# A change to a kernel

A Trainium2 kernel in raw Bass. Each change is traced through the code before it is run; then its result is given, and at the end why.

## The inputs

From the reference program:

~~~python
kernel_name = 'mk_prb_d1_jaxref_r8_5cb91b'
~~~

The reference program's inputs, by name, type and shape:

~~~text
L0_attn_x: float32 [16, 256, 128]
L0_attn_Wq: float32 [128, 128]
L0_attn_bq: float32 [128]
L0_attn_Wk: float32 [128, 128]
L0_attn_bk: float32 [128]
L0_attn_Wv: float32 [128, 128]
L0_attn_bv: float32 [128]
L0_attn_Wo: float32 [128, 128]
L0_attn_bo: float32 [128]
L0_attn_rel_k: float32 [257, 8]
L0_attn_rel_v: float32 [257, 8]
L0_ffn_W1: float32 [512, 128]
L0_ffn_b1: float32 [512]
L0_ffn_W2: float32 [128, 512]
L0_ffn_b2: float32 [128]
~~~

## The kernel

This version passes the check below. Parts that the changes do not touch are left out, as marked.

~~~python
import math
from contextlib import ExitStack
import numpy as np
import concourse.bass as bass
from concourse import mybir
F32 = mybir.dt.float32
F16 = mybir.dt.float16
BF16 = mybir.dt.bfloat16
U32 = mybir.dt.uint32
ALU = mybir.AluOpType
ACT = mybir.ActivationFunctionType
X_AXIS = mybir.AxisListType.X
B, S, D = 16, 256, 128
# ... lines 14 to 17 left out
FF = 4 * D
P = 128
TOK = B * S
KH = S // P
FT = FF // P
# ... lines 23 to 25 left out
QN = 32
# ... lines 27 to 30 left out
COLS = H * QN
CH = 4
NCH = TOK // (CH * P)
# ... lines 34 to 46 left out
def wait(eng, sem, value):
    if isinstance(value, int) and value <= 0:
        return
    eng.wait_ge(sem, value)
def layer_kernel(nc, x, wqT, bq, wkT, bk, wvT, bv, woT, bo, rel_kT, rel_v, w1T, b1, w2T, b2, out):
    ctx = ExitStack()
    with ctx:
        def sb(name, shape, dt):
            return ctx.enter_context(nc.sbuf_tensor(name, shape, dt))
        def sem(name):
            return ctx.enter_context(nc.semaphore(name))
        q_dram = nc.dram_tensor("q_dram", (2, D, TOK), F16, kind="Internal").ap()
        qr_dram = nc.dram_tensor("qr_dram", (2, D, TOK), F16, kind="Internal").ap()
# ... lines 60 to 62 left out
        identf = sb("identf", [P, P], F32)
        identb = sb("identb", [P, P], BF16)
        negid = sb("negid", [P, P], BF16)
        hmask = sb("hmask", [P, HH], F32)
        kst = sb("kst", [KR, G, TOK], F16)
        e4 = sb("e4", [KR, EW], F16)
        qbd = sb("qbd", [KR, 2, G, HH, 8 * QN], F16)
        qrel = sb("qrel", [KR, H, J, 8 * Q0], F16)
        by_q_room = sb("by_q_room", [P, 4 * Q0 * H * J * 2], F16)
        qrel_by_q = by_q_room[0:KR, :].rearrange("p (x q m y) -> p x q m y", x=4, q=Q0, y=2)
        v_sb = sb("v_sb", [P, TOK // P, G, VC], F16)
        gv = sb("gv", [P, NU, RC], F16)
        attT = sb("attT", [P, B, S], F32)
        xr = sb("xr", [P, BG, S, HD], F32)
        big = sb("big", [P, 2 * 8 * KH * COLS], F32)
        probs = big[:, :].bitcast(F16).rearrange("p (s x k b c) -> p s x k b c", s=2, x=2, b=8, k=KH)
        at = [0]
        def carve(shape, dt=F32):
            n = int(np.prod(shape)) * (2 if dt == F16 else 4) // 4
# ... lines 82 to 84 left out
            if dt == F16:
                v = v.bitcast(F16)
            if len(shape) == 1:
                return v
            names = " ".join("abcd"[:len(shape)])
            return v.rearrange(f"p ({names}) -> p {names}", **{c: n for c, n in zip("abcd", shape)})
        x_sb = carve([TOK // P, D])
        xn = carve([2, CH, D])
        xT = carve([2, CH * P])
        hid = carve([2, FT, CH * P], F16)
        q_hi, q_lo = carve([TOK], F16), carve([TOK], F16)
        k_hi, k_lo = carve([TOK], F16), carve([TOK], F16)
        p32 = sb("p32", [P, 2, KH, COLS], F32)
        p32_flat = p32[:, :, :, :].rearrange("p s k c -> p (s k c)")
        w1_sb = p32_flat[:, 0:2 * FF].rearrange("p (w n) -> p w n", w=2)
        eraw = p32_flat[0:KR, 2 * FF:2 * FF + EW]
        gvraw = attT[:, :, :].rearrange("p b s -> p (b s)")[:, 0:NU * HD].rearrange("p (u d) -> p u d", d=HD)
        xr_flat = xr[:, :, :, :].rearrange("p b s d -> p (b s d)")
        place = [0]
        def in_xr(n, dt=F32):
            words = n * (2 if dt == F16 else 4) // 4
            piece = xr_flat[:, place[0]:place[0] + words]
            place[0] += words
            return piece.bitcast(F16) if dt == F16 else piece
# ... lines 109 to 115 stand in the diff
        wo_sb = in_xr(D)
        wv_by_d = in_xr(D)
        place[0] = 0
# ... lines 119 to 125 stand in the diff
        wthr = sb("wthr", [P, 4], F32)
        wneg_flat = attT[:, :, :].rearrange("p b s -> p (b s)")[:, NU * HD:NU * HD + 2 * FF]
        wneg = wneg_flat.rearrange("p (w n) -> p w n", w=2)
        q_rooms = (by_q_room[:, 0:4 * FF], wneg_flat.bitcast(F16), p32_flat[:, 0:2 * FF].bitcast(F16))
        q_nat = [q_rooms[r].rearrange("p (s n b q) -> p s n b q", s=2, n=NQB, b=4) for r in (0, 1, 2, 1)]
        vare = sb("vare", [P, 2, CH], F32)
        rstd = sb("rstd", [P, 2, CH], F32)
        shift = sb("shift", [P, 2, CH], F32)
        neghalf = sb("neghalf", [P, 2 * CH], F32)
        s0 = sb("s0", [P, COLS], BF16)
        mx = sb("mx", [P, COLS], BF16)
        mcol = sb("mcol", [P, 2, G], BF16)
        own = sb("own", [P, 2, D], F32)
        obd_flat = own[:, :, :].rearrange("p s n -> p (s n)")
        stats = obd_flat[:, 0:2 * CH * 6].rearrange("p (s t n) -> p s t n", s=2, t=CH)
        mv = obd_flat[:, 2 * CH * 6:2 * CH * 9].rearrange("p (s t n) -> p s t n", s=2, t=CH)
        ps_s = ctx.enter_context(nc.psum_tensor("ps_s", [P, 2, KH, COLS], F32))
        ps_t = ctx.enter_context(nc.psum_tensor("ps_t", [P, 512], F32))
        ps_o = ctx.enter_context(nc.psum_tensor("ps_o", [P, 512], F32))
        ps_r = ctx.enter_context(nc.psum_tensor("ps_r", [P, 512], F32))
        ps_y = ctx.enter_context(nc.psum_tensor("ps_y", [P, 512], F32))
        q_out = [sem(f"q_out{i}") for i in range(BG)]
        nat_out = [sem(f"nat_out{i}") for i in range(2)]
        q_in = [sem(f"q_in{i}") for i in range(BG)]
# ... lines 150 to 170 left out
def stack_keys(eng, v, i, signal):
    cols = bass.ds(i * (2 * CH * P), 2 * CH * P)
# ... lines 173 to 175 left out
def save_rest(eng, v, i, signal):
    own = bass.ds(i * (2 * CH), 2 * CH)
# ... lines 178 to 187 left out
def down_part(nc, v, bank, fs, hid_used):
    for f in fs:
        for t in range(CH):
            for x in range(2):
                ins = nc.tensor.matmul(bank[:, P * t:P * t + P], v["hid"][:, x, f, P * t:P * t + P],
                                       v["w16"][:, 1, P * f:P * f + P], start=(f == 0 and x == 0 and t == 0),
                                       stop=False, skip_group_check=True)
        if hid_used is not None:
            ins.then_inc(hid_used, 1)
def add_bias(nc, v, bank, which):
    return nc.tensor.matmul(bank.rearrange("p (t n) -> p t n", t=CH), v["pick"][0:64, :],
                            v["bhl"][0:64, which, :].rearrange("p (o n) -> p o n", o=1).to_broadcast([64, CH, D]),
                            start=False, stop=True, skip_group_check=True)
def key_low(nc, v, c):
    own = slice(CH * P * c, CH * P * c + CH * P)
    return nc.vector.scalar_tensor_tensor(out=v["k_lo"][:, own], in0=v["ps_r"][:, :], scalar=v["bcol"][:, 1:2],
                                          in1=v["k_hi"][:, own], op0=ALU.add, op1=ALU.subtract)
def value_parts(v, c):
    own = v["v_sb"][:, CH * c:CH * c + CH, :, :]
    return v["ps_y"][:, :].rearrange("p (t g e) -> p t g e", t=CH, g=G), own[:, :, :, 0:VD], own[:, :, :, VD:VC]
def pair_words(v, x, q, n):
    src = v["qrel"][:, :, :, :].rearrange("p h j c -> p (h j c)").bitcast(U32).rearrange("p (m x q) -> p x q m", m=H * J, x=4)
    dst = v["by_q_room"][0:KR, :].bitcast(U32).rearrange("p (x q m) -> p x q m", x=4, q=Q0)
    return src[:, x, q:q + n, :], dst[:, x, q:q + n, :]
def half_pair(nc, v, x, half):
    src, dst = pair_words(v, x, Q0 // 2 * half, Q0 // 2)
    nc.gpsimd.tensor_copy(dst, src).then_inc(v["by_q_ready"], 1)
def build_first(nc, v):
# ... lines 216 to 222 stand in the diff
    wqkv, bvb, bobb, bo2b, onesf, bcol = v["wqkv"], v["bvb"], v["bobb"], v["bo2b"], v["onesf"], v["bcol"]
    wthr, wneg = v["wthr"], v["wneg"]
    w1_sb, wabs, wdiv, rcol = v["w1_sb"], v["wabs"], v["wdiv"], v["rcol"]
    stats, mv, vare, rstd, shift, neghalf = v["stats"], v["mv"], v["vare"], v["rstd"], v["shift"], v["neghalf"]
# ... lines 227 to 232 stand in the diff
    with ctx:
        def sem(name):
            return ctx.enter_context(nc.semaphore(name))
        w_in, b_in, row_in, ff_in, pad_in = sem("w_in"), sem("b_in"), sem("row_in"), sem("ff_in"), sem("pad_in")
        x_in = [sem(f"x_in{i}") for i in range(4)]
        relv_out, gv_in, pads_ready, e_in = sem("relv_out"), sem("gv_in"), sem("pads_ready"), sem("e_in")
        ones_ready, ident_ready, zero_ready = sem("ones_ready"), sem("ident_ready"), sem("zero_ready")
        dve_step, zero_q = sem("dve_step"), sem("zero_q")
        wabs_ready, gamma_ready = sem("wabs_ready"), sem("gamma_ready")
        w1_ready, w2_ready, wv_ready = sem("w1_ready"), sem("w2_ready"), sem("wv_ready")
        var_ready, power_ready, rstd_ready, xn_ready = sem("var_ready"), sem("power_ready"), sem("rstd_ready"), sem("xn_ready")
        xnT_ready, xT_ready = sem("xnT_ready"), sem("xT_ready")
# ... lines 245 to 252 stand in the diff
        x_t = x.rearrange("b (h p) d -> p (b h) d", p=P)
        def tiles(c, n=CH):
            return slice(c * n, c * n + n)
        def third(j):
            return slice(NU // 3 * j, NU // 3 * j + NU // 3)
        def natural(t):
            return t.rearrange("p (b n q) -> p n b q", b=2, q=QN)
        def group_of(c):
            return [g for g, members in enumerate(GROUPS) if c in members][0]
        @block.sync
        def _(sp):
            half = TOK // P // 2
            sp.dma_start(x_sb[:, 0:CH, :], x_t[:, 0:CH, :]).then_inc(x_in[0], 16)
            sp.dma_start(wqkv[:, 0, :], v["wqT"]).then_inc(w_in, 16)
# ... lines 267 to 276 stand in the diff
            sp.dma_start(x_sb[:, half:, :], x_t[:, half:, :]).then_inc(x_in[3], 16)
            sp.dma_start(relv_dram[0:PAD, :], v["rel_v"][0:1, :].to_broadcast([PAD, HD])).then_inc(relv_out, 16)
            sp.dma_start(relv_dram[PAD:PAD + NREL, :], v["rel_v"][:, :]).then_inc(relv_out, 16)
            sp.dma_start(relv_dram[PAD + NREL:2 * S, :],
                         v["rel_v"][NREL - 1:NREL, :].to_broadcast([2 * S - PAD - NREL, HD])).then_inc(relv_out, 16)
            sp.wait_ge(relv_out, 48)
            win = bass.AP(tensor=relv_dram.tensor, offset=0, ap=[[HD, P], [1, NU * HD]])
            sp.dma_start(gvraw.rearrange("p u d -> p (u d)"), win).then_inc(gv_in, 16)
            sp.wait_ge(pads_ready, 2)
            for s in range(PARTS):
                for j in range(J):
                    r0, c0 = 32 * s + HD * j, PAD - (J - 1) + j
                    sp.dma_start(eraw[r0:r0 + HD, c0:c0 + NREL], v["rel_kT"]).then_inc(e_in, 16)
            def queries(i):
                sp.wait_ge(nat_hi_ready, 2 * i + 2)
                sp.wait_ge(nat_lo_ready, 2 * i + 2)
                save_natural(sp, v, i)
            def keys(i):
                sp.wait_ge(klo_ready, 2 * i + 2)
                stack_keys(sp, v, i, kst_in)
            def rest(i):
                sp.wait_ge(y_ready, 2 * i + 2)
                save_rest(sp, v, i, y_out)
            queries(0)
# ... lines 301 to 309 left out
            load_rel_queries(sp, v, 0, 0)
            sp.wait_ge(nat_out[0], 32)
            sp.wait_ge(nat_out[1], 32)
            load_queries(sp, v, 0, 0)
            rest(1)
            queries(2)
            keys(2)
            rest(2)
            sp.wait_ge(qhi_ready, NCH)
            save_queries(sp, v, 1, 0)
        @block.scalar
        def _(act):
            act.dma_start(w1_sb[:, 0, :], v["w1T"]).then_inc(ff_in, 16)
            act.dma_start(w1_sb[:, 1, :].rearrange("p (t n) -> p t n", t=FT),
                          v["w2T"].rearrange("(t p) n -> p t n", p=P)).then_inc(ff_in, 16)
            with nc.allow_non_contiguous_dma(reason="end rows of rel_k"):
                for end in range(2):
                    src = bass.AP(tensor=v["rel_kT"].tensor, offset=end * (NREL - 1), ap=[[0, KR // HD], [NREL, HD], [1, 1]])
                    act.dma_start(rcol[:, end:end + 1], src).then_inc(pad_in, 16)
            def copy_xT(c):
                act.wait_ge(xnT_ready, c + 1)
                wait(act, v_ready, c - 1)
                nc.scalar.activation(xT[:, c % 2, :], ps_t[:, :], ACT.Copy).then_inc(xT_ready, 1)
# ... lines 333 to 343 stand in the diff
                    act.wait_ge(w1_ready, 1)
                    act.wait_ge(w2_ready, 1)
                if c == 6:
                    act.wait_ge(nat_out[1], 32)
                    act.wait_ge(qhi_ready, 4)
                    act.wait_ge(qlo_ready, 4)
                nc.scalar.activation(q_nat[c // 2][:, 0, :, 2 * (c % 2):2 * (c % 2) + 2, :], natural(ps_o[:, :]),
                                     ACT.Identity, bias=bcol[:, 0:1]).then_inc(nat_hi_ready, 1)
            def normalize(c):
                act.wait_ge(rstd_ready, group_of(c) + 1)
                wait(act, xnT_ready, c - 1)
                for t in range(CH):
                    last = nc.scalar.activation(xn[:, c % 2, t, :], x_sb[:, c * CH + t, :], ACT.Identity,
                                                bias=shift[:, c % 2, t:t + 1], scale=rstd[:, c % 2, t:t + 1])
                last.then_inc(xn_ready, 1)
            act.wait_ge(x_in[0], 16)
            normalize(0)
            act.wait_ge(w_in, 48)
# ... lines 362 to 368 stand in the diff
                        if c + 1 == first:
                            act.wait_ge(x_in[i], 16)
                    normalize(c + 1)
                query_high(c)
                for f in range(FT):
                    hidden(c, f)
                act.wait_ge(k_ready, c + 1)
                nc.scalar.activation(k_hi[:, tiles(c, CH * P)], ps_r[:, :], ACT.Identity,
# ... lines 377 to 382 stand in the diff
                if c in GV_CHUNKS:
                    j = GV_CHUNKS.index(c)
                    act.wait_ge(gv_in, 16)
                    nc.scalar.activation(gv[:, third(j), 0:HD], gvraw[:, third(j), :], ACT.Copy).then_inc(gv_hi_ready, 1)
            act.wait_ge(qlo_ready, NCH)
            save_queries(act, v, 1, 1)
        @block.gpsimd
        def _(pool):
            nc.gpsimd.memset(identf[:, :], 0.0).then_inc(zero_ready, 1)
            nc.gpsimd.memset(onesf, 1.0).then_inc(ones_ready, 1)
            nc.gpsimd.memset(neghalf[:, :], -0.5).then_inc(ones_ready, 1)
# ... lines 394 to 400 stand in the diff
                own = slice(members[0] % 2, members[0] % 2 + len(members))
                nc.gpsimd.tensor_tensor(rstd[:, own, :].rearrange("p a t -> p (a t)"),
                                        vare[:, own, :].rearrange("p a t -> p (a t)"),
                                        neghalf[:, 0:CH * len(members)], ALU.pow).then_inc(power_ready, 1)
                pool.wait_ge(power_ready, g + 1)
                nc.gpsimd.tensor_tensor(shift[:, own, :].rearrange("p a t -> p (a t)"),
                                        mv[:, own, :, :].rearrange("p a t n -> p (a t) n")[:, :, 0],
                                        rstd[:, own, :].rearrange("p a t -> p (a t)"), ALU.mult).then_inc(rstd_ready, 1)
            def residues(part, s, c):
                pool.wait_ge((nat_hi_ready, nat_lo_ready)[s], c + 1)
                own = part.rearrange("p (n j x q y) -> p n j x q y", n=NQB, j=J, x=B // 2, y=2)[:, :, :, c, :, :]
                for b in range(2):
# ... lines 413 to 430 stand in the diff
                    residues(q_hi, 0, c).then_inc(qhi_ready, 1)
                residues(q_lo, 1, c).then_inc(qlo_ready, 1)
                if c == E_CHUNK:
                    pool.wait_ge(qlo_ready, c + 1)
                    pool.wait_ge(e_hi_ready, 1)
                    nc.gpsimd.tensor_tensor(e4[32:64, :], eraw[32:64, :], e4[32:64, :], ALU.subtract).then_inc(v["e_ready"], 1)
                    pool.wait_ge(v["e_ready"], 1)
                if c in GV_CHUNKS:
                    j = GV_CHUNKS.index(c)
                    pool.wait_ge(gv_hi_ready, j + 1)
                    nc.gpsimd.tensor_tensor(gv[:, third(j), 2 * HD:RC], gvraw[:, third(j), :], gv[:, third(j), 0:HD], ALU.subtract)
                if c == BY_Q_CHUNK:
                    pool.wait_ge(v["qrel_in"], 16 * PARTS * 4)
                    pool.wait_ge(nat_out[0], 32)
                    for part in range(2):
                        half_pair(nc, v, 0, part)
        @block.vector
        def _(dve):
            done = [0]
            def step(ins):
                done[0] = done[0] + 1
                ins.then_inc(dve_step, 1)
                dve.wait_ge(dve_step, done[0])
            def sums(c):
                for t in range(CH):
                    last = nc.vector.bn_stats(stats[:, c % 2, t, :], x_sb[:, c * CH + t, :])
                return last
            def variance(g, last):
                step(last)
                own = slice(GROUPS[g][0] % 2, GROUPS[g][0] % 2 + len(GROUPS[g]))
                st, m = (t[:, own, :, :].rearrange("p a t n -> p (a t) n") for t in (stats, mv))
                nc.vector.tensor_tensor(m[:, :, 0], st[:, :, 1], st[:, :, 4], ALU.add)
                nc.vector.tensor_tensor(m[:, :, 1], st[:, :, 1], st[:, :, 4], ALU.subtract)
                step(nc.vector.tensor_tensor(m[:, :, 2], st[:, :, 2], st[:, :, 5], ALU.add))
                nc.vector.tensor_scalar(m[:, :, 0], m[:, :, 0], -0.5, None, ALU.mult)
                nc.vector.tensor_scalar(m[:, :, 2], m[:, :, 2], 1.0 / D, LN_EPS, ALU.mult, ALU.add)
                step(nc.vector.tensor_tensor(m[:, :, 1], m[:, :, 1], m[:, :, 1], ALU.mult))
                nc.vector.scalar_tensor_tensor(out=vare[:, own, :].rearrange("p a t -> p (a t)"), in0=m[:, :, 1], scalar=0.25,
                                               in1=m[:, :, 2], op0=ALU.mult, op1=ALU.add).then_inc(var_ready, 1)
            def low_input(c):
                dve.wait_ge(xhi_ready, c + 1)
                nc.vector.tensor_tensor(xT16[:, c % 2, 1, :], ps_t[:, :], xT16[:, c % 2, 0, :], ALU.subtract).then_inc(xlo_ready, 1)
            def query_low(c):
                dve.wait_ge(nat_hi_ready, c + 1)
                for b in range(2):
                    hi, lo = (q_nat[c // 2][:, s, :, 2 * (c % 2) + b, :] for s in range(2))
                    ins = nc.vector.scalar_tensor_tensor(
                        out=lo, in0=ps_o[:, S * b:S * b + S].rearrange("p (n q) -> p n q", q=QN),
                        scalar=bcol[:, 0:1], in1=hi, op0=ALU.add, op1=ALU.subtract)
                ins.then_inc(nat_lo_ready, 1)
            def add_hidden(c):
                dve.wait_ge(f_ready, c + 1)
                nc.vector.tensor_tensor(x_sb[:, tiles(c), :], ps_f.rearrange("p (t n) -> p t n", t=CH),
# ... lines 484 to 496 stand in the diff
            dve.wait_ge(ff_in, 32)
            for w in range(2):
                last = nc.vector.tensor_reduce(wabs[:, w:w + 1], w1_sb[:, w, :], X_AXIS, ALU.add,
                                               apply_absolute_value=True)
            last.then_inc(wabs_ready, 1)
            dve.wait_ge(x_in[1], 16)
            variance(1, sums(1))
            dve.wait_ge(gamma_ready, 1)
            step(nc.vector.tensor_scalar(wdiv[:, :], ps_f[:, 0:2], 1.0 / (FF * D), Q_EPS, ALU.mult, ALU.add))
            step(nc.vector.tensor_scalar(wthr[:, 0:2], wdiv[:, :], 0.5, None, ALU.mult))
            step(nc.vector.tensor_scalar(wthr[:, 2:4], wdiv[:, :], -0.5, None, ALU.mult))
            def ternary(w, signal):
                step(nc.vector.tensor_scalar(wneg[:, w, :], w1_sb[:, w, :], wthr[:, 2 + w:3 + w], None, ALU.is_lt))
                nc.vector.scalar_tensor_tensor(out=w16[:, w, :], in0=w1_sb[:, w, :], scalar=wthr[:, w:w + 1],
                                               in1=wneg[:, w, :], op0=ALU.is_gt, op1=ALU.subtract).then_inc(signal, 1)
            ternary(0, w1_ready)
# ... lines 513 to 529 stand in the diff
                    sums(2)
                if c == 1:
                    dve.wait_ge(x_in[3], 16)
                if c + 3 < NCH:
                    last = sums(c + 3)
                    if c % 2 == 0:
                        variance(group_of(c + 3), last)
            for c in range(NCH):
                if c > 0:
                    next_sums(c)
# ... lines 540 to 545 stand in the diff
                    hidden_low(c, f)
                if c < NCH - 1:
                    dve.wait_ge(khi_ready, c + 1)
                    key_low(nc, v, c).then_inc(klo_ready, 1)
                    low_input(c + 1)
                    values(c)
                if 0 < c < 4:
                    nc.vector.memset(gv[:, third(c - 1), HD:2 * HD], 1.0)
                if c == 4:
                    dve.wait_ge(ident_ready, 1)
                    nc.vector.tensor_copy(identb[:, :], identf[:, :])
                    nc.vector.tensor_scalar(negid[:, :], identf[:, :], -1.0, None, ALU.mult)
                    nc.vector.tensor_reduce(hmask[:, :], identf[:, :].rearrange("p (q h) -> p h q", h=HH), X_AXIS, ALU.add)
                if c == 0:
                    ternary(1, w2_ready)
                    dve.wait_ge(pad_in, 32)
                    mid = PAD + M
                    nc.vector.tensor_copy(eraw[:, 0:mid], rcol[:, 0:1].to_broadcast([KR, mid])).then_inc(pads_ready, 1)
                    nc.vector.tensor_copy(eraw[:, mid:], rcol[:, 1:2].to_broadcast([KR, EW - mid])).then_inc(pads_ready, 1)
        @block.tensor
        def _(pe):
            def transpose(c):
                pe.wait_ge(xn_ready, c + 1)
                wait(pe, xlo_ready, c)
                for t in range(CH):
# ... lines 571 to 585 stand in the diff
            nc.tensor.matmul(ps_f[:, 0:2], onesf, wabs[:, :], start=True, stop=True).then_inc(gamma_ready, 1)
            pe.wait_ge(ident_ready, 1)
            transpose(0)
            pe.wait_ge(w_in, 48)
            for c in range(NCH):
                pe.wait_ge(xT_ready, c + 1)
                wait(pe, nat_lo_ready, c)
                nc.tensor.matmul(ps_o[:, :], wqkv[:, 0, :], xT[:, c % 2, :], start=True, stop=True).then_inc(q_ready, 1)
# ... lines 594 to 599 stand in the diff
                    if c == 1:
                        pe.wait_ge(w2_ready, 1)
                        pe.wait_ge(bias_ready, 1)
                    down(c - 1, 0)
                    down(c - 1, 1)
                up(c, 2)
                if c > 0:
                    down(c - 1, 2)
                    down(c - 1, 3)
                    add_bias(nc, v, ps_f, 0).then_inc(f_ready, 1)
                up(c, 3)
                wait(pe, klo_ready, c)
# ... lines 612 to 618 stand in the diff
                for t in range(CH):
                    nc.tensor.matmul(ps_y[:, P * t:P * t + P], xT[:, c % 2, P * t:P * t + P], wv_by_d,
                                     start=(t == 0), stop=False, skip_group_check=True)
                add_bias(nc, v, ps_y[:, :], 1).then_inc(v_ready, 1)
def build_main(nc, v):
    q_out, nat_out = v["q_out"], v["nat_out"]
    kst, e4, qbd, qrel, qrel_by_q, v_sb, gv, probs = v["kst"], v["e4"], v["qbd"], v["qrel"], v["qrel_by_q"], v["v_sb"], v["gv"], v["probs"]
    s0, p32, rT, land, rrden, wo_sb = v["s0"], v["p32"], v["rT"], v["land"], v["rrden"], v["wo_sb"]
    attT, mx, mcol, rel_dram = v["attT"], v["mx"], v["mcol"], v["rel_dram"]
    own, hmask = v["own"], v["hmask"]
    identb, negid = v["identb"], v["negid"]
    ps_s, ps_o, ps_r, ps_y = v["ps_s"], v["ps_o"], v["ps_r"], v["ps_y"]
    ps_tb = v["ps_t"][:, 0:COLS // 2].bitcast(BF16).rearrange("p (g n) -> p g n", g=G)
    PIECE = 8 * QN // 4
    NDMA = PARTS * 4
    LOADS = G
    HALVES = (((2, 1), (3, 0)), ((3, 1),), (), (), ((0, 0),), ((0, 1),), ((1, 0), (1, 1)), ((2, 0),))
    y_dram, out, ps_t = v["y_dram"], v["out"], v["ps_t"]
    OUT_PARTS = [(bg, qh) for qh in range(KH) for bg in range(BG)]
    NT = TOK // P
    y_sb = v["big"][:, 0:NT * D].rearrange("p (t n) -> p t n", n=D)
    y_v, y_src = (t.rearrange("p (b h) d -> p h b d", h=KH) for t in (y_sb, y_dram))
    banks = ((ps_s[:, 0, 0, :], ps_s[:, 0, 1, :]), (ps_s[:, 1, 0, :], ps_s[:, 1, 1, :]), (ps_s[:, 0, 0, :], ps_s[:, 0, 1, :]), (ps_t[:, :], ps_o[:, :]))
    OUT_ORDER = (0, 1, 3, 2)
# ... lines 643 to 647 left out
    with ctx:
        def sem(name):
            return ctx.enter_context(nc.semaphore(name))
# ... lines 651 to 659 left out
        rel_ready, rel_zero, rel_moved = sem("rel_ready"), sem("rel_zero"), sem("rel_moved")
# ... lines 661 to 666 left out
        wo_in = sem("wo_in")
# ... lines 668 to 709 left out
        def _(pool):
            def low_part(qb, k):
# ... lines 712 to 718 left out
                nc.gpsimd.tensor_tensor(probs[:, k // 8, 1, 1, k % 8, :], p32[:, k % 2, 1, :],
                                        probs[:, k // 8, 0, 1, k % 8, :], ALU.subtract).then_inc(lo1_ready, 1)
# ... lines 721 to 760 left out
        def _(sp):
# ... lines 762 to 777 left out
            def body(qb, last):
                for bg in range(BG):
# ... lines 780 to 791 left out
                    wait(sp, scores_ready, 8 * (su - 1))
# ... lines 793 to 822 left out
        def _(pe):
            def scores(qb, k):
# ... lines 825 to 828 left out
                if isinstance(qb, int) and qb == 0 and S * k == (NCH - 2) * CH * P:
                    pe.wait_ge(v["kst_last"], 16 * PARTS * G)
                for kh in range(KH):
                    wait(pe, (exp0_ready, exp_ready)[kh], UNITS * qb + k - 1)
                    bank = ps_s[:, k % 2, kh, :]
                    for g in range(G):
                        rhs = qbd[:, k // 8, g, :, QN * (k % 8):QN * (k % 8) + QN]
                        nc.tensor.matmul(bank[:, P * g:P * g + P], kst[:, g, S * k + P * kh:S * k + P * kh + P], rhs,
                                         start=(g == 0), stop=False, skip_group_check=True)
                    for q in range(Q0):
                        rhs = qrel_by_q[:, k % 8 // 2, q, :, k % 2]
                        first = ESTART - QN * qb + P * kh - J * q
                        ins = nc.tensor.matmul(bank.rearrange("p (h q j) -> p h q j", q=Q0, j=J)[:, :, q, :], e4[:, first:first + P],
                                               rhs.rearrange("p (h j) -> p h j", j=J),
                                               start=False, stop=(q == Q0 - 1), skip_group_check=True)
                    ins.then_inc((half_ready, scores_ready)[kh], 1)
            def pv(qb, k):
# ... lines 846 to 848 left out
                wait(pe, own_ready, n // 2)
                room = slice(P * (n % 2), P * (n % 2) + P)
                for kh in range(KH):
                    for x, low in ((0, 0), (1, 0), (0, 1)):
                        for g in range(G):
                            val = v_sb[:, KH * k + kh, g, VD * low:VD * low + VD]
                            ins = nc.tensor.matmul(ps_o[32 * g:32 * g + 32, room], val, probs[:, k // 8, x, kh, k % 8, P * g:P * g + P],
                                                   start=(kh == 0 and x == 0 and low == 0), stop=(kh == KH - 1 and low == 1),
                                                   skip_group_check=True)
                ins.then_inc(pv_ready, 1)
            def relative(qb, bg, part):
                first, last = sum(REL_PARTS[:part]), sum(REL_PARTS[:part + 1])
                ends = (qb, bg, first) >= (NQB - 1, BG - 1, QH)
                bank = ps_y if ends else ps_r
                if first % QH == 0 and not ends:
                    wait(pe, rel_moved, 2 * (BG * qb + bg) + first // QH)
# ... lines 865 to 871 left out
                for kh in range(KH):
                    for x in range(2):
                        rows = (RC, 2 * HD)[x]
                        for j in range(4):
                            q = first - 4 * s + 4 * j + s
                            part_of = probs[:, bg, x, kh, :, :].rearrange("p b (g q h) -> p (b g) q h", g=G, h=HH)[:, :, q, :]
                            ins = nc.tensor.matmul(bank[32 * j:32 * j + rows, own], gv[:, P * kh + S - 1 - q - QN * qb, 0:rows], part_of,
                                                   start=(first % QH == 0 and kh == 0 and x == 0), stop=(kh == KH - 1 and x == 1),
                                                   skip_group_check=True)
                if last % QH == 0:
                    ins.then_inc(rel_ready, 1)
# ... lines 883 to 893 left out
            def turn_back(half):
                bank = (ps_r, ps_y)[half]
                pe.wait_ge(turned, half + 1)
                for low in range(2):
                    nc.tensor.matmul(bank[:, 0:P], rT[:, half, 2 * P * low:2 * P * low + P], identf[:, :],
                                     start=(low == 0), stop=False, skip_group_check=True)
                pe.wait_ge(spread_ready, half + 1)
                nc.tensor.matmul(bank[:, P:2 * P], rT[:, half, P:2 * P], identf[:, :], start=False, stop=True,
                                 skip_group_check=True).then_inc(back_ready, 1)
            def project(m):
# ... lines 904 to 914 left out
                for half in range(2):
                    wait(pe, y_sum_ready, half + 1 if m == 2 else 0)
                    for b in range(4):
                        b0 = 8 * bg + 4 * half + b
                        ins = nc.tensor.matmul(banks[m][half][:, P * b:P * b + P], attT[:, b0, P * qh:P * qh + P], wo_sb,
                                               start=True, stop=True)
                    ins.then_inc(out_ready, 1)
            def body(qb, last):
                for k in range(UNITS):
# ... lines 924 to 931 left out
                    wait(pe, mcol_ready, n)
                    for g in range(G):
                        ins = nc.tensor.transpose(ps_tb[:, g, :], mx[:, P * g:P * g + P], identb[:, :])
                    ins.then_inc(maxT_ready, 1)
# ... lines 936 to 940 left out
                    for kh in range(KH):
                        for g in range(G):
                            ins = nc.tensor.matmul(ps_s[:, k % 2, kh, P * g:P * g + P],
                                                   mcol[:, k % 2, g:g + 1].to_broadcast([P, P]), negid[:, :],
                                                   start=False, stop=(g == G - 1), skip_group_check=True)
                        ins.then_inc((shifted0, shifted)[kh], 1)
# ... lines 947 to 964 left out
        def _(act):
            def copy_half(qb, k):
                n = UNITS * qb + k
                act.wait_ge(half_ready, n + 1)
                wait(act, max_ready, n)
                nc.scalar.activation(s0[:, :], ps_s[:, k % 2, 0, :], ACT.Copy).then_inc(half_copied, 1)
            def move_relative(qb, bg, half):
                done = 2 * (BG * qb + bg) + half + 1
                act.wait_ge(rel_ready, done)
                wait(act, rel_out[half], 16 * (BG * qb + bg))
                nc.scalar.activation(rT[:, half, :].rearrange("p (h s b) -> p h s b", h=H, b=8),
                                     ps_r[:, :].rearrange("p (s b h) -> p h s b", s=4, h=H), ACT.Copy).then_inc(rel_moved, 1)
            def exponentials(qb, k):
                n = UNITS * qb + k
                act.wait_ge(shifted0, n + 1)
                wait(act, lo0_ready, n)
                heads_last(ps_y[:, :], k, 0).then_inc(exp0_ready, 1)
                act.wait_ge(shifted, n + 1)
                wait(act, lo1_ready, n - 1)
                heads_last(p32[:, k % 2, 1, :], k, 1).then_inc(exp_ready, 1)
            def heads_last(dst, k, kh):
                return nc.scalar.activation(dst.rearrange("p (g q h) -> p g q h", g=G, h=HH),
                                            ps_s[:, k % 2, kh, :].rearrange("p (g h q) -> p g q h", g=G, h=HH), ACT.Exp, scale=SCALE)
            def high_part(qb, k, kh):
                n = UNITS * qb + k
                if kh == 0:
                    act.wait_ge(exp0_ready, n + 1)
                    if k % 8 == 0:
                        wait(act, rel_ready, 2 * (BG * qb + k // 8 - 1))
# ... lines 994 to 1003 left out
                nc.scalar.activation(probs[:, k // 8, 0, kh, k % 8, :], (ps_y[:, :], p32[:, k % 2, 1, :])[kh],
                                     ACT.Copy).then_inc((hi0_ready, hi_ready)[kh], 1)
# ... lines 1006 to 1029 left out
        def _(dve):
            def maximum(qb, k):
# ... lines 1032 to 1034 left out
                nc.vector.tensor_tensor(mx[:, :], s0[:, :], ps_s[:, k % 2, 1, :], ALU.max).then_inc(max_ready, 1)
            def low_part(qb, k):
                dve.wait_ge(hi0_ready, UNITS * qb + k + 1)
                nc.vector.tensor_tensor(probs[:, k // 8, 1, 0, k % 8, :], ps_y[:, :],
                                        probs[:, k // 8, 0, 0, k % 8, :], ALU.subtract).then_inc(lo0_ready, 1)
            def own_pair(qb, k):
                pair = (UNITS * qb + k) // 2
                dve.wait_ge(pv_ready, 2 * pair + 2)
                wait(dve, out_summed, pair)
                nc.vector.tensor_tensor(own[:, :, :].rearrange("p s (q h) -> p (s q) h", h=HH),
                                        ps_o[:, 0:2 * P].rearrange("p (q h) -> p q h", h=HH),
                                        hmask[:, :].rearrange("p (o h) -> p o h", o=1).to_broadcast([P, 2 * QN, HH]),
# ... lines 1047 to 1054 left out
            def denominators(m, piece):
                if piece == 0:
                    dve.wait_ge(land_in[m % 2], 16 * LOADS * (m // 2 + 1))
                if piece == 0:
                    wait(dve, att_ready, m - 1)
# ... lines 1060 to 1062 left out
            def body(qb, last):
                for k in range(UNITS):
                    n = UNITS * qb + k
                    dve.wait_ge(maxT_ready, n + 1)
                    wait(dve, shifted, n - 1)
                    nc.vector.tensor_reduce(mcol[:, k % 2, :], ps_tb, X_AXIS, ALU.max).then_inc(mcol_ready, 1)
                    if qb == 0 and k == 2:
                        dve.wait_ge(rest_ready, 1)
                        own = bass.ds(TOK // P - CH, CH)
                        nc.vector.tensor_tensor(v["x_sb"][:, own, :], ps_r[:, :].rearrange("p (t n) -> p t n", t=CH),
# ... lines 1073 to 1093 left out
            v4, v_hi, v_lo = value_parts(v, NCH - 1)
            nc.vector.tensor_copy(v_hi, v4).then_inc(last_value_high, 1)
            dve.wait_ge(last_value_high, 1)
            nc.vector.tensor_tensor(v_lo, v4, v_hi, ALU.subtract)
            maximum(0, 0)
            loop(dve, body)
            def turn(half):
# ... lines 1101 to 1109 left out
                nc.vector.tensor_copy(den, own.to_broadcast([P, G, HD, HH])).then_inc(spread_ready, 1)
            def finish(half):
                bank = (ps_r, ps_y)[half]
                sums = block_of_att(BG * NQB - 1)[:, 4 * half:4 * half + 4]
                added, spread = (bank[:, P * i:P * i + P].rearrange("p (x s b) -> p x b s", x=4, s=4) for i in range(2))
# ... lines 1115 to 1143 left out
def kernel(**inputs):
    import concourse.bacc as bacc
    from concourse.bass_utils import run_bass_kernel_spmd
    names = {"L0_attn_x": "x", "L0_attn_Wq": "wqT", "L0_attn_bq": "bq", "L0_attn_Wk": "wkT", "L0_attn_bk": "bk",
             "L0_attn_Wv": "wvT", "L0_attn_bv": "bv", "L0_attn_Wo": "woT", "L0_attn_bo": "bo",
             "L0_attn_rel_k": "rel_kT", "L0_attn_rel_v": "rel_v", "L0_ffn_W1": "w1T", "L0_ffn_b1": "b1",
# ... lines 1150 to 1161 left out
~~~

## The check

Each version is built for the chip and then run in the instruction-level simulator with its race detector on. The run must end, and the outputs must be finite and agree with the reference within bounds. A version can fail by a data race, a semaphore race, a deadlock, NaN or inf, wrong values, a read of memory that it has not written, or a refusal by the build. The simulator fills memory that was never written with NaN and refuses most reads of bytes that still belong to an earlier tile. The race detector takes semaphore waits and drains, with what follows from them, as order. Queue order serves between TensorE's matmuls and transposes, except in the row-tile case below; on another engine it does not order a compute instruction's write after an earlier compute instruction's read, whatever the distance. It also counts as data races, when nothing orders them, two engines on one PSUM bank and 32-partition quadrant, reads included; two matmuls from different row tiles of one tiling mode into one bank and quadrant; and two Pool instructions in which different Q7 cores both read or both write the same 16 partitions, the cores being counted from each operand's start partition. A wait on an engine's compute instruction covers its earlier compute instructions. Most reads of SBUF or PSUM bytes last written under another tensor's name are refused, padding included.

## Change 1, to the kernel above

~~~diff
--- before.py
+++ after.py
@@ -109,7 +109,7 @@
         wqkv = in_xr(3 * D).rearrange("p (w n) -> p w n", w=3)
         bvb, bobb, bo2b, onesf = in_xr(D), in_xr(D), in_xr(D), in_xr(P)
         w16 = in_xr(2 * FF, F16).rearrange("p (w n) -> p w n", w=2)
-        hf = in_xr(2 * CH * P).rearrange("p (s n) -> p s n", s=2)
+        b1f, b1hl = in_xr(FF), in_xr(FF, F16)
         xT16 = in_xr(4 * CH * P, F16).rearrange("p (s x n) -> p s x n", s=2, x=2)
         bhl = in_xr(2 * D, F16).rearrange("p (w n) -> p w n", w=2)
         pick = in_xr(P, F16)
@@ -119,7 +119,7 @@
         land = in_xr(2 * 4 * 8 * QN).rearrange("p (s x y n) -> p s x y n", s=2, x=8, y=4)
         rrden = in_xr(2 * 8 * QN).rearrange("p (s n) -> p s n", s=2)
         rT = in_xr(2 * 512).rearrange("p (s n) -> p s n", s=2)
-        bcol = sb("bcol", [P, 2 + FT], F32)
+        bcol = sb("bcol", [P, 2], F32)
         rcol = sb("rcol", [KR, 2], F32)
         wabs = sb("wabs", [P, 2], F32)
         wdiv = sb("wdiv", [P, 2], F32)
@@ -216,7 +216,7 @@
     x = v["x"]
     relv_dram = v["relv_dram"]
     q_nat = v["q_nat"]
-    w16, hf, xT16, bhl, pick = v["w16"], v["hf"], v["xT16"], v["bhl"], v["pick"]
+    w16, xT16, bhl, pick, b1f, b1hl = v["w16"], v["xT16"], v["bhl"], v["pick"], v["b1f"], v["b1hl"]
     x_sb, xn, xT, hid = v["x_sb"], v["xn"], v["xT"], v["hid"]
     q_hi, q_lo, k_hi, k_lo = v["q_hi"], v["q_lo"], v["k_hi"], v["k_lo"]
     e4, v_sb, gv, gvraw, eraw = v["e4"], v["v_sb"], v["gv"], v["gvraw"], v["eraw"]
@@ -227,6 +227,7 @@
     identf, identb, negid, hmask, wv_by_d = v["identf"], v["identb"], v["negid"], v["hmask"], v["wv_by_d"]
     ps_s, ps_t, ps_o, ps_r, ps_y = v["ps_s"], v["ps_t"], v["ps_o"], v["ps_r"], v["ps_y"]
     ps_f = ps_s[:, 1, 1, :]
+    ps_h = (ps_s[:, 0, 0, :], ps_s[:, 0, 1, :], ps_s[:, 1, 0, :])
     E_CHUNK, GV_CHUNKS, BY_Q_CHUNK = 2, (3, 4, 5), 6
     GROUPS = ((0,), (1,), (2, 3), (4, 5), (6, 7))
     ctx = ExitStack()
@@ -245,8 +246,10 @@
         q_ready, k_ready, v_ready = sem("q_ready"), sem("k_ready"), sem("v_ready")
         nat_hi_ready, nat_lo_ready = sem("nat_hi_ready"), sem("nat_lo_ready")
         qhi_ready, khi_ready, qlo_ready, klo_ready = sem("qhi_ready"), sem("khi_ready"), sem("qlo_ready"), sem("klo_ready")
+        pick_zero, pick_ready, b1_in, b1_hi_ready, b1_ready = sem("pick_zero"), sem("pick_ready"), sem("b1_in"), sem("b1_hi_ready"), sem("b1_ready")
+        v_hi_ready = sem("v_hi_ready")
         v_copied, h_ready, hid_used, f_ready, y_ready = sem("v_copied"), sem("h_ready"), sem("hid_used"), sem("f_ready"), sem("y_ready")
-        hhi_ready, hlo_ready, xhi_ready, xlo_ready = sem("hhi_ready"), (sem("hlo_ready0"), sem("hlo_ready1")), sem("xhi_ready"), sem("xlo_ready")
+        hhi_ready, hlo_ready, xhi_ready, xlo_ready = sem("hhi_ready"), sem("hlo_ready"), sem("xhi_ready"), sem("xlo_ready")
         bias_ready, e_hi_ready, gv_hi_ready = sem("bias_ready"), sem("e_hi_ready"), sem("gv_hi_ready")
         nat_out, q_out, kst_in, y_out = v["nat_out"], v["q_out"], v["kst_in"], v["y_out"]
         block = ctx.enter_context(nc.Block())
@@ -267,10 +270,9 @@
             sp.dma_start(x_sb[:, CH:2 * CH, :], x_t[:, CH:2 * CH, :]).then_inc(x_in[1], 16)
             sp.dma_start(wqkv[:, 1, :], v["wkT"]).then_inc(w_in, 16)
             sp.dma_start(wqkv[:, 2, :], v["wvT"]).then_inc(w_in, 16)
+            sp.dma_start(b1f[0:64, :], v["b1"].rearrange("(o d) -> o d", o=1).to_broadcast([64, FF])).then_inc(b1_in, 16)
             sp.dma_start(bcol[:, 0:1], v["bq"].rearrange("(p o) -> p o", o=1)).then_inc(b_in, 16)
             sp.dma_start(bcol[:, 1:2], v["bk"].rearrange("(p o) -> p o", o=1)).then_inc(b_in, 16)
-            with nc.allow_non_contiguous_dma(reason="512 bias values"):
-                sp.dma_start(bcol[:, 2:2 + FT], v["b1"].rearrange("(t p) -> p t", p=P)).then_inc(b_in, 16)
             for t, src in ((bvb, "bv"), (bobb, "bo"), (bo2b, "b2")):
                 sp.dma_start(t, v[src].rearrange("(o d) -> o d", o=1).to_broadcast([P, D])).then_inc(row_in, 16)
             sp.dma_start(x_sb[:, 2 * CH:half, :], x_t[:, 2 * CH:half, :]).then_inc(x_in[2], 16)
@@ -333,11 +335,12 @@
                 nc.scalar.activation(xT16[:, c % 2, 0, :], ps_t[:, :], ACT.Copy).then_inc(xhi_ready, 1)
             def hidden(c, f):
                 act.wait_ge(h_ready, c * FT + f + 1)
-                wait(act, hlo_ready[1 - f // 2], FT // 2 * (c + f // 2 - 1) + f % 2 + 1)
-                nc.scalar.activation(hf[:, f % 2, :], ps_s[:, 0, f % 2, :], ACT.Relu, bias=bcol[:, 2 + f:3 + f])
                 wait(act, hid_used, (c - 1) * FT + f + 1)
-                nc.scalar.activation(hid[:, 0, f, :], ps_s[:, 0, f % 2, :], ACT.Relu,
-                                     bias=bcol[:, 2 + f:3 + f]).then_inc(hhi_ready, 1)
+                nc.scalar.activation(hid[:, 0, f, :], ps_h[(c * FT + f) % 3], ACT.Relu).then_inc(hhi_ready, 1)
+            def value_high(c):
+                act.wait_ge(v_ready, c + 1)
+                v4, v_hi, v_lo = value_parts(v, c)
+                nc.scalar.activation(v_hi, v4, ACT.Copy).then_inc(v_hi_ready, 1)
             def query_high(c):
                 act.wait_ge(q_ready, c + 1)
                 if c == 2:
@@ -362,7 +365,7 @@
             nc.scalar.activation(wv_by_d.rearrange("p (g d h) -> p g d h", g=G, d=HD),
                                  wqkv[:, 2, :].rearrange("p (g h d) -> p g d h", g=G, d=HD), ACT.Copy).then_inc(wv_ready, 1)
             copy_xT(0)
-            act.wait_ge(b_in, 48)
+            act.wait_ge(b_in, 32)
             for c in range(NCH):
                 if c < NCH - 1:
                     for i, first in enumerate((0, 1, 2, 4)):
@@ -377,6 +380,7 @@
                                      bias=bcol[:, 1:2]).then_inc(khi_ready, 1)
                 if c < NCH - 1:
                     copy_xT(c + 1)
+                    value_high(c)
                 if c == E_CHUNK:
                     act.wait_ge(e_in, 16 * PARTS * J)
                     nc.scalar.activation(e4[:, :], eraw[:, :], ACT.Copy).then_inc(e_hi_ready, 1)
@@ -394,7 +398,12 @@
             pool.wait_ge(zero_ready, 1)
             nc.gpsimd.affine_select(out=identf[:, :], in_=identf[:, :], compare_op=ALU.not_equal, fill=1.0, base=0,
                                     pattern=[[-1, P]], channel_multiplier=1).then_inc(ident_ready, 1)
+            nc.gpsimd.memset(pick[0:64, :], 0.0).then_inc(pick_zero, 1)
+            pool.wait_ge(pick_zero, 1)
+            for row in (0, 32):
+                nc.gpsimd.memset(pick[row:row + 1, :], 1.0).then_inc(pick_ready, 1)
             pool.wait_ge(ones_ready, 2)
+            pool.wait_ge(pick_ready, 2)
             def inverse_deviation(g):
                 members = GROUPS[g]
                 pool.wait_ge(var_ready, g + 1)
@@ -413,18 +422,18 @@
                     ins = nc.gpsimd.tensor_copy(own[:, :, :, :, b],
                                                 q_nat[c // 2][:, s, :, 2 * (c % 2) + b, :].rearrange("p n (q j) -> p n j q", j=J))
                 return ins
-            def hidden_low(c, f):
-                pool.wait_ge(hhi_ready, c * FT + f + 1)
-                nc.gpsimd.tensor_tensor(hid[:, 1, f, :], hf[:, f % 2, :], hid[:, 0, f, :], ALU.subtract).then_inc(hlo_ready[0], 1)
             nc.gpsimd.memset(v["qbd"][:, :, :, :, :].rearrange("p s g h c -> p (s g h c)").bitcast(F32), 0.0).then_inc(zero_q, 1)
             nc.gpsimd.memset(v["qrel"][:, :, :, :].rearrange("p h j c -> p (h j c)").bitcast(F32), 0.0).then_inc(zero_q, 1)
             inverse_deviation(0)
+            pool.wait_ge(b1_in, 16)
+            nc.gpsimd.tensor_copy(b1hl[0:64, :], b1f[0:64, :]).then_inc(b1_hi_ready, 1)
+            pool.wait_ge(b1_hi_ready, 1)
+            nc.gpsimd.tensor_tensor(b1hl[32:64, :], b1f[32:64, :], b1hl[32:64, :], ALU.subtract).then_inc(b1_ready, 1)
+            pool.wait_ge(b1_ready, 1)
             inverse_deviation(1)
             for c in range(NCH):
                 if c > 0:
                     residues(q_hi, 0, c).then_inc(qhi_ready, 1)
-                hidden_low(c, 0)
-                hidden_low(c, 1)
                 if c % 2 == 0 and c + 2 < NCH:
                     inverse_deviation(group_of(c + 2))
                 if c == 0:
@@ -484,13 +493,11 @@
                                         x_sb[:, tiles(c), :], ALU.add).then_inc(y_ready, 1)
             def hidden_low(c, f):
                 dve.wait_ge(hhi_ready, c * FT + f + 1)
-                nc.vector.tensor_tensor(hid[:, 1, f, :], hf[:, f % 2, :], hid[:, 0, f, :],
-                                        ALU.subtract).then_inc(hlo_ready[1], 1)
+                nc.vector.scalar_tensor_tensor(out=hid[:, 1, f, :], in0=ps_h[(c * FT + f) % 3], scalar=0.0,
+                                               in1=hid[:, 0, f, :], op0=ALU.max, op1=ALU.subtract).then_inc(hlo_ready, 1)
             def values(c):
-                dve.wait_ge(v_ready, c + 1)
+                dve.wait_ge(v_hi_ready, c + 1)
                 v4, v_hi, v_lo = value_parts(v, c)
-                nc.vector.tensor_copy(v_hi, v4).then_inc(v_copied, 1)
-                dve.wait_ge(v_copied, 2 * c + 1)
                 nc.vector.tensor_tensor(v_lo, v4, v_hi, ALU.subtract).then_inc(v_copied, 1)
             dve.wait_ge(x_in[0], 16)
             variance(0, sums(0))
@@ -513,17 +520,14 @@
             low_input(0)
             dve.wait_ge(row_in, 48)
             step(nc.vector.tensor_tensor(bo2b, bo2b, bobb, ALU.add))
-            nc.vector.memset(pick[0:64, :], 0.0)
             nc.vector.tensor_copy(bhl[0:64, 0, :], bo2b[0:64, :])
             by_d = "p (g h d) -> p g d h"
             step(nc.vector.tensor_copy(bhl[0:64, 1, :].rearrange("p (g d h) -> p g d h", g=G, d=HD),
                                        bvb[0:64, :].rearrange(by_d, g=G, d=HD)))
-            for row in (0, 32):
-                nc.vector.memset(pick[row:row + 1, :], 1.0)
             nc.vector.tensor_tensor(bhl[32:64, 0, :], bo2b[32:64, :], bhl[32:64, 0, :], ALU.subtract)
             low_bias = bhl[32:64, 1, :].rearrange("p (g d h) -> p g d h", g=G, d=HD)
             nc.vector.tensor_tensor(low_bias, bvb[32:64, :].rearrange(by_d, g=G, d=HD), low_bias, ALU.subtract).then_inc(bias_ready, 1)
-            dve.wait_ge(b_in, 48)
+            dve.wait_ge(b_in, 32)
             def next_sums(c):
                 if c == 0:
                     dve.wait_ge(x_in[2], 16)
@@ -540,6 +544,8 @@
                 query_low(c)
                 if c == 0:
                     next_sums(c)
+                for f in range(FT // 2):
+                    hidden_low(c, f)
                 if c > 0:
                     add_hidden(c - 1)
                 for f in range(FT // 2, FT):
@@ -571,15 +577,16 @@
                     ins = nc.tensor.transpose(ps_t[:, P * t:P * t + P], xn[:, c % 2, t, :], identf[:, :])
                 ins.then_inc(xnT_ready, 1)
             def up(c, f):
-                wait(pe, hhi_ready, c * FT + f - 1)
+                wait(pe, hlo_ready, c * FT + f - 2)
+                bank = ps_h[(c * FT + f) % 3]
                 for x in range(2):
-                    ins = nc.tensor.matmul(ps_s[:, 0, f % 2, :], w16[:, 0, P * f:P * f + P], xT16[:, c % 2, x, :],
-                                           start=(x == 0), stop=(x == 1))
-                ins.then_inc(h_ready, 1)
+                    nc.tensor.matmul(bank, w16[:, 0, P * f:P * f + P], xT16[:, c % 2, x, :], start=(x == 0), stop=False)
+                nc.tensor.matmul(bank, b1hl[0:64, P * f:P * f + P], pick[0:64, 0:1].to_broadcast([64, CH * P]),
+                                 start=False, stop=True).then_inc(h_ready, 1)
             def down(c, f):
                 if f == 0:
                     wait(pe, y_ready, c)
-                pe.wait_ge(hlo_ready[f // 2], FT // 2 * c + f % 2 + 1)
+                pe.wait_ge(hlo_ready, FT * c + f + 1)
                 down_part(nc, v, ps_f, (f,), hid_used)
             pe.wait_ge(ones_ready, 2)
             pe.wait_ge(wabs_ready, 1)
@@ -594,6 +601,9 @@
                 if c == 0:
                     pe.wait_ge(w1_ready, 1)
                 pe.wait_ge(xlo_ready, c + 1)
+                if c == 0:
+                    pe.wait_ge(pick_ready, 2)
+                    pe.wait_ge(b1_ready, 1)
                 up(c, 0)
                 up(c, 1)
                 if c > 0:
@@ -612,7 +622,7 @@
                 nc.tensor.matmul(ps_r[:, :], wqkv[:, 1, :], xT[:, c % 2, :], start=True, stop=True).then_inc(k_ready, 1)
                 if c < NCH - 1:
                     transpose(c + 1)
-                wait(pe, v_copied, 2 * c)
+                wait(pe, v_copied, c)
                 if c == 0:
                     pe.wait_ge(wv_ready, 1)
                     pe.wait_ge(bias_ready, 1)
~~~

### Trace

1. Hunks in order.
 - xr layout: `hf` goes; `b1f` (FF words) and `b1hl` (FF halves) come in ahead of `xT16`, `bhl`, `pick`, `wo_sb`, `wv_by_d`.
 - `bcol` shrinks to 2 columns. `ps_h` names three banks of `ps_s`; `ps_f` keeps the fourth.
 - Semaphores: new `pick_zero`, `pick_ready`, `b1_in`, `b1_hi_ready`, `b1_ready`, `v_hi_ready`; `hlo_ready` becomes one.
 - SP: b1 is loaded broadcast on 64 rows; `b_in` totals 32.
 - ACT: `hidden` is one Relu from `ps_h`; `value_high` is new.
 - Pool: builds `pick` and `b1hl`, loses `hidden_low`.
 - DVE: `hidden_low` takes all four f and reads PSUM; `values` keeps only the subtraction; the `pick` memsets leave.
 - PE: `up` rotates three banks and adds a bias matmul; `down` and `v_copied` thresholds change.

2. Bank rotation. Tile n = 4c+f uses bank n%3, last used by n-3. `wait(pe, hlo_ready, c * FT + f - 2)` asks for n-2 increments, so tile n-3 has been subtracted, and DVE waited for `hhi_ready` first. n=0,1,2: no wait. n=3: hlo 1. n=17 (c=4, f=1): hlo 15, tile 14 done, bank 2. n=31: hlo 29, tile 28, bank 1. Both readers are covered. ACT and DVE do not read one bank at once, since DVE waits `hhi_ready` n+1.

3. Does this cycle? At c=1 PE does up(1,0) (hlo 2), up(1,1) (hlo 3), down(0,0), down(0,1), up(1,2) (hlo 4), down(0,2), down(0,3), f_ready, up(1,3) (hlo 5). hlo 5 is hidden_low(1,0), needing hidden(1,0), needing h_ready 5 and hid_used 1, both earlier on PE. DVE does hidden_low(1,0) and (1,1) before `add_hidden(0)`; f_ready 1 needs only hlo 4. At c=7, up(7,3) needs hlo 29 and down(6,3) needs hlo 28. No loop of waits.

4. `hid` reuse: hid[:,0,f] waits hid_used 4(c-1)+f+1, the matching down. hid[:,1,f] follows through `hhi_ready`. Ordered.

5. Values. ACT `value_high(c)` waits v_ready c+1; DVE `values(c)` waits v_hi_ready c+1; PE waits v_copied c before refilling `ps_y`. At c=0 the v matmuls wait `wv_ready` and `bias_ready`, set before DVE's loop. ACT runs copy_xT(c+1) before value_high(c), so DVE low_input(c+1) is fed before it blocks in values(c). Progress holds for c=0 to 6; chunk 7 is handled in main.

6. Removed Pool waits. `hidden_low` on Pool waited `hhi_ready`, placing ACT's normalize before later rstd writes. Can inverse_deviation(2) at c=0 now overwrite rstd slot 1 before normalize(1) reads it? It waits var_ready 3, from next_sums(0), after query_low(0) waited nat_hi_ready 1, which ACT signals after normalize(1). For c=2 and 4 the preceding `residues(q_hi, 0, c)` waits nat_hi_ready c+1, after normalize(c+1). Both are ordered. DVE's rewrite of vare and mv at c=2 follows hidden_low(1,3), hence hhi 8, hence normalize(2), hence rstd_ready 3.

7. b1 values. Rows 0 to 63 get the fp16 copy; rows 32 to 63 become b1 minus that copy. `pick` has ones in rows 0 and 32. The matmul adds hi+lo for feature P*f+p, then Relu: DVE's max with 0.0 minus hi gives the low part. The DVE instruction has one PSUM input. Pool core shifts (start partition 32) are separated by `pick_zero`, `pick_ready`, `b1_hi_ready` and `b1_ready`. PE waits `pick_ready` 2 and `b1_ready` 1 before the first use. No Pool operand is in PSUM, as the Trainium skill's GPSIMD page requires.

8. xr layout in words. COLS=512 (a `ps_s` bank), so H=16, HD=8; with BG=2, xr holds 4096 words.
 - Before: wqkv 0-384, four rows to 896, w16 to 1408, hf to 2432, xT16 to 3456, bhl to 3584, pick to 3648, wo_sb 3648-3776, wv_by_d to 3904.
 - After `place[0] = 0`: land 2048, rrden to 2560, rT 2560-3584. Previously wo_sb lay just beyond rT.
 - After: b1f 1408-1920, b1hl to 2176, xT16 to 3200, bhl to 3328, pick to 3392, wo_sb 3392-3520, wv_by_d to 3648.
 The bounds hold, but wo_sb now lies inside rT half 1 (3072-3584).

9. Is the overlap live? `rT[:, half, :]` is filled by ACT's `move_relative`, whose waits are `rel_ready` and `rel_out`; `turn_back(1)` reads rT words 0-384 of half 1, i.e. 3072-3456, which reaches into wo_sb. `project` reads `wo_sb` for every output part. `wo_in` is a semaphore of main, so a DMA there loads wo_sb. The printed ACT code has no wait on `wo_in` before writing rT. The issue point of that load is left out: a load before or during the loop collides with the ACT copies, and one issued while half 1 is still turning back collides too. To keep clear of these accesses a load would have to be held until after turn_back(1), and the old disjoint layout demanded no such hold.

10. Do `pick` and `bhl` suffer likewise? They now both sit in rT half 1. Their last use is the final chunk's bias in main, whose rest_ready is consumed at unit 2. rT is first written after rel_ready, raised by the same PE queue later. That one is ordered by PE issue and the wait.

11. Weighing. Banks, counts, bias arithmetic and removed Pool waits all close. The layout shift is the one fault: 256 words fewer ahead of wo_sb move it under rT, with no printed wait between the `wo_in` load and rT's writers. The likely first report is an unordered DMA write against the ACT copy into rT; if that happens to be ordered, the projection would use overwritten weights. The hidden load position leaves real room for a pass.

Verdict before the run: it fails with a data race (chance of passing: 36 in 100).

### Result

The version failed with a data race.

~~~text
RaceCondition: Single-core race (core 0)
WRITE(xr) without proper synchronization with prior op WRITE(xr) that updates wo_in to 16, but this WRITE only waited on wo_in >= 0. The prior op is SDMA packets on HWDGE queue of SP (qSPDynamicHW) engines 0,1,2,3,4,5,6,7 (#224 on engine 0).
Prior Instruction I-2672 :  SP DMACopy out=[dt.float32@xr_set+3392:[[16384, 8], [1, 128]]] in=[dt.float32@in_woT_set:[[128, 8], [1, 128]]] queue=qSPDynamicHW mode=Copy oob_is_err=True cce_op=AluOpType.bypass single_packet=False ant_dge_precooked=False  update:S[wo_in]+=16
Current Instruction I-14552 : ACT Activation wait:S[rel_out1]>=32 out=[dt.float32@xr_set+3072:[[4096, 128], [1, 512]]] in=[dt.float32@ps_r_set:[[512, 128], [1, 16], [16, 32]], 0, 1, 0] func=ActivationFunctionType.Copy  update:S[rel_moved]++1
  Fi
~~~

## Trying a fix

Steps 8 and 9 found it: the SP DMA I-2672 (the prior write, `update:S[wo_in]+=16`) fills `xr` at 3392 for 128 words, inside the 3072 to 3584 that ACT's I-14552 writes as `rT` half 1. That copy waits for `rel_out1` 32, not for `wo_in`.

~~~diff
--- before.py
+++ after.py
@@ -114,4 +114,5 @@
         bhl = in_xr(2 * D, F16).rearrange("p (w n) -> p w n", w=2)
         pick = in_xr(P, F16)
+        place[0] += 2 * D
         wo_sb = in_xr(D)
         wv_by_d = in_xr(D)
~~~

The skip of 256 words puts `wo_sb` back at 3648 to 3776 and `wv_by_d` at 3776 to 3904, beyond `rT`'s end at 3584 and inside the 4096 words of `xr`. The load and the copies then share no byte, and no wait is added. `pick`, `bhl` and `b1hl` stay under main's tiles, but their PE reads precede the `rel_ready` increments. A later race in left-out main code, or wrong values, could still show; both seem unlikely. Chance of passing: 88 in 100.

The patched version passed the check.

The pass confirms that moving `wo_sb` clear of `rT` removes the race, and the patched version was not run on a chip. The patch cures the fault without adding any order. It gives up the 256 words of `xr` that the smaller layout had saved: the first carving leaves words 3392 to 3648 unused, though `rT` in the second carving still covers them up to 3584. The forecast's order for `pick` and `bhl` rests partly on left-out lines. No other printed place needs mending.

## Why change 1 failed

A DMA write and an ACT write to the same bytes of `xr` need order between them. Where the DMA comes first, a wait for the full count of that DMA's semaphore, made by ACT itself or by an engine whose later signal ACT waits for, gives the ACT write this order; the message reports that this order is missing. Before the change no such order was needed: `hf` took 1024 words where `b1f` and `b1hl` take 768, and `wo_sb` began at 3648, beyond the end of `rT`.

A chip would be harmed: `project` would read overwritten weights, or a late DMA would overwrite relative sums. The Trainium skill's DMA page says that only the full completion count shows landed data.

The trace in hindsight. The forecast of a data race was right, and step 8 decided it by recounting the layout. Step 9 left the issue point of the `wo_in` load open because those lines are left out. The message shows that in the simulated run the load came before the reported ACT write, and that nothing ordered this write after it. The extents and the lack of a printed wait were already in the code.

Step 11 named the likely first report, and the run bore it out.

To carry over. When a tensor in a buffer carved twice by a running offset changes size, add up again the start of every later piece and compare it with the second carving, above all a piece that stays live into the later phase, as `wo_sb` does.
